# A change to a kernel

A Trainium2 kernel in Tile for eight cores. Each change is traced through the code before it is run; then its result is given, and at the end why.

## The inputs

From the reference program:

~~~python
kernel_name = 'mk_perceiver_d1_seqx_r4_db39cf'
~~~

The reference program's inputs, by name, type and shape, before any split over the cores:

~~~text
x: bfloat16 [1, 256, 1024]
ctx_4096: bfloat16 [1, 4096, 1024]
L0_xattn_Wq: bfloat16 [1024, 4096]
L0_xattn_Wk: bfloat16 [1024, 512]
L0_xattn_Wv: bfloat16 [1024, 512]
L0_xattn_Wo: bfloat16 [4096, 1024]
L0_attn_qkv_w: bfloat16 [12288, 1024]
L0_attn_out_w: bfloat16 [1024, 4096]
L0_attn_gate_w: bfloat16 [4096, 1024]
L0_attn_norm_w: bfloat16 [4096]
L0_ffn_A: bfloat16 [4, 16, 1024]
L0_ffn_B: bfloat16 [4, 1024, 16]
L0_ffn_Wr: bfloat16 [4, 1024]
~~~

## The kernel

This version passes the check below.

~~~python
import math
import numpy as np
import ml_dtypes
import concourse.bass as bass
from concourse import mybir
BF = mybir.dt.bfloat16
F32 = mybir.dt.float32
ACT = mybir.ActivationFunctionType
ALU = mybir.AluOpType
CORES = ("core_a", "core_b", "hbm")
def input_shard_spec():
    return {
        "ctx_4096": (None, CORES, None),
        "L0_xattn_Wq": (None, CORES),
        "L0_xattn_Wo": (CORES, None),
        "L0_attn_qkv_w": (CORES, None),
        "L0_attn_out_w": (None, CORES),
        "L0_attn_gate_w": (CORES, None),
        "L0_attn_norm_w": (CORES,),
    }
def _decay_table():
    H = 32
    base = 1.0 / 2.0 ** (8.0 / H)
    factor = 1.0 - 1 / (32 - 1 + 1e-05) + 1e-05
    slope = base ** (np.arange(H) + 1.0) * factor
    f = np.concatenate([np.arange(256), np.arange(128)])
    diff = f[None, :] - np.arange(128)[:, None]
    d = np.where(diff >= 0, np.exp(-slope[:, None, None] * np.maximum(diff, 0)), 0.0)
    d = d.reshape(8, 4, 128, 384).transpose(0, 2, 1, 3).reshape(8, 128, 4 * 384)
    return np.ascontiguousarray(d).astype(ml_dtypes.bfloat16)
def kernel(tc, ins, outs):
    nc = tc.nc
    x = ins["x"][0]
    ctx = ins["ctx_4096"][0]
    Wq, Wk, Wv, Wo = (ins["L0_xattn_" + n] for n in ("Wq", "Wk", "Wv", "Wo"))
    qkv_w, out_w, gate_w, norm_w = (ins["L0_attn_" + n] for n in ("qkv_w", "out_w", "gate_w", "norm_w"))
    A, B, Wr = (ins["L0_ffn_" + n] for n in ("A", "B", "Wr"))
    out = outs[0][0]
    cbf = np.zeros((128, 256), np.float32)
    cbf[:, :128] = np.eye(128)
    cbf[:, 128:] = 1.0
    cst_bf = nc.inline_tensor(cbf.astype(ml_dtypes.bfloat16), name="cst_bf")
    a = np.arange(128)
    cst_m = nc.inline_tensor(((a[:, None] % 32 == a[None, :] % 32) * 0.25).astype(np.float32), name="cst_m")
    cst_d = nc.inline_tensor(_decay_table(), name="cst_d")
    from contextlib import ExitStack
    with ExitStack() as es:
        E = es.enter_context
        pool = E(tc.sbuf_pool(name="main", bufs=1))
        pp = E(tc.sbuf_pool(name="pt", bufs=6))
        sm = E(tc.sbuf_pool(name="small", bufs=1))
        phase = ExitStack()
        bank = [phase.enter_context(tc.psum_pool(name="pa", bufs=8))]
        def T(name, shape, dt=BF, p=None, tag=None):
            return (p or pool).tile(shape, dt, name=name, tag=tag or name)
        def PT():
            return bank[0].tile([128, 1024], BF, name="t", tag="t")
        def PF():
            return bank[0].tile([128, 512], F32, name="t", tag="t")
        E(tc.manual_schedule(engines={mybir.EngineType.PE, mybir.EngineType.Activation, mybir.EngineType.DVE}))
        pid = nc.gpsimd.partition_id()
        cb = T("cb", [128, 256])
        xs = T("xs", [128, 2, 1024], tag="xs")
        cx = T("cx", [128, 4, 1024])
        wk = T("wk", [128, 8, 512])
        wv = T("wv", [128, 8, 512])
        wkg = T("wkg", [128, 8, 128])
        wvg = T("wvg", [128, 8, 128])
        wq = T("wq", [128, 8, 512])
        wo = T("wo", [128, 4, 1024])
        nat = T("nat", [128, 16, 1024])
        ow = T("ow", [128, 8, 512])
        nw = T("nw", [128, 4])
        dt_ = T("dt", [128, 4, 384])
        mm = T("mm", [128, 128], F32)
        aw = T("aw", [68, 1024])
        bnat = T("bnat", [128, 8, 64])
        xown = T("xown", [128, 256])
        cr = ctx.rearrange("(p k) c -> p k c", k=4)
        wkr = Wk.rearrange("(k p) n -> p k n", p=128)
        wvr = Wv.rearrange("(k p) n -> p k n", p=128)
        nc.sync.dma_start(out=cx[:, 0, :], in_=cr[:, 0, :])
        nc.scalar.dma_start(out=cb[:], in_=cst_bf[:, :])
        nc.sync.dma_start(out=cx[:, 1, :], in_=cr[:, 1, :])
        nc.scalar.dma_start(out=cx[:, 2, :], in_=cr[:, 2, :])
        nc.sync.dma_start(out=cx[:, 3, :], in_=cr[:, 3, :])
        nc.scalar.dma_start(out=wk[:, 0:4, :], in_=wkr[:, 0:4, :])
        nc.sync.dma_start(out=wk[:, 4:8, :], in_=wkr[:, 4:8, :])
        nc.sync.dma_start(out=xs[:], in_=x.rearrange("(p t) c -> p t c", t=2))
        for i in range(2):
            nc.sync.dma_start(out=wv[:, 4 * i : 4 * i + 4, :], in_=wvr[:, 4 * i : 4 * i + 4, :])
        nc.sync.dma_start(out=wq[:], in_=Wq.rearrange("(k p) n -> p k n", p=128))
        warm = sm.tile([128, 1], F32, name="warm")
        nc.gpsimd.memset(warm[:], 0.0)
        nc.scalar.activation(out=warm[:], in_=warm[:], func=ACT.Exp)
        g = pid // 2
        gs = nc.gpsimd.snap(g * 128)
        nc.gpsimd.tensor_copy(out=wkg[:], in_=wk[:, :, bass.ds(gs, 128)])
        nc.gpsimd.tensor_copy(out=wvg[:], in_=wv[:, :, bass.ds(gs, 128)])
        def late_loads(after):
            pid_sp = nc.sync.partition_id()
            SYNC = mybir.DependencyInfo(mybir.DependencyClass.Sync, mybir.DependencyReason.DATA)
            def late(eng, o, i):
                d = eng.dma_start(out=o, in_=i)
                tc.add_manual_dep(d.ins, after.ins.name, SYNC, reason="bulk loads behind the K/V exchange")
            qr = qkv_w.rearrange("(b p) c -> p b c", p=128)
            late(nc.sync, wo[:], Wo.rearrange("(h p) n -> p h n", p=128))
            for i in range(3):
                late(nc.sync, nat[:, 4 * i : 4 * i + 4, :], qr[:, 4 * i : 4 * i + 4, :])
            late(nc.sync, nat[:, 12:16, :], gate_w.rearrange("(b p) c -> p b c", p=128))
            late(nc.sync, ow[:], out_w.rearrange("(k p) n -> p k n", p=128))
            late(nc.sync, aw[0:64, :], A.rearrange("e r c -> (e r) c"))
            late(nc.sync, aw[64:68, :], Wr[:, :])
            late(nc.sync, mm[:], cst_m[:, :])
            for e in range(4):
                late(nc.sync, bnat[:, :, e * 16 : e * 16 + 16], B[e].rearrange("(k p) r -> p k r", p=128))
            with nc.allow_non_contiguous_dma(reason="512 gains"):
                late(nc.sync, nw[:], norm_w.rearrange("(h p) -> p h", p=128))
            late(nc.sync, dt_[:].rearrange("p h f -> p (h f)"), cst_d[bass.ds(pid_sp, 1), :, :].rearrange("o p f -> p (o f)"))
            xo = x[bass.ds(pid_sp * 32, 32), :].rearrange("(p t) (q n) -> q t p n", t=2, q=4)
            for q in range(4):
                for t in range(2):
                    late(nc.sync, xown[q * 32 + t * 16 : q * 32 + t * 16 + 16, :], xo[q, t])
        ident = cb[:, 0:128]
        ones = cb[:, 128:256]
        mhalf = T("mhalf", [128, 1], F32, sm)
        nc.gpsimd.memset(mhalf[:], -0.5)
        kb = T("kb", [128, 8, 512])
        vb = T("vb", [128, 8, 4, 128])
        kr = T("kr", [128, 8, 512])
        vr = T("vr", [128, 8, 512])
        y1 = T("y1", [128, 4, 2, 256], tag="y")
        y1r = T("y1r", [128, 8, 256])
        ho = T("ho", [128, 8, 32])
        hT = T("hT", [128, 8, 256])
        y2 = T("y2", [128, 4, 2, 256], tag="y")
        y2r = T("y2r", [128, 8, 256])
        ss = T("ss", [128, 8], F32)
        ssr = T("ssr", [128, 8], F32)
        ex = T("ex", [128, 2, 68], F32)
        exr = T("exr", [32, 8, 68], F32)
        fo = T("fo", [128, 256])
        far = T("far", [128, 8, 256])
        cc = E(
            tc.collective(
                replica_groups=[list(range(8))],
                shared_outs=[kr[:], vr[:], y1r[:], hT[:], y2r[:], ssr[:], exr[:], far[:]],
                sems=10,
            )
        )
        def xchg(k, dst, src, **kw):
            inc = cc.remote_dma_broadcast_einops(dst, src, remote_sem=cc.sems[k], **kw)
            cc.wait_inc(cc.sems[k], inc, acquire=[dst])
        def ln_rows(src, dst, n):
            st = sm.tile([128, 2, 6], F32, name="st%d" % n)
            mv = sm.tile([128, 2], F32, name="mv%d" % n)
            rs = sm.tile([128, 1], F32, name="rs%d" % n)
            for h in range(2):
                nc.vector.bn_stats(out=st[:, h, :], in_=src[:, h * 512 : h * 512 + 512])
            nc.vector.bn_aggr(out=mv[:], in_=st[:].rearrange("p a b -> p (a b)"))
            nc.vector.tensor_scalar(out=rs[:], in0=mv[:, 1:2], scalar1=1e-5, scalar2=None, op0=ALU.add)
            nc.gpsimd.tensor_tensor(out=rs[:], in0=rs[:], in1=mhalf[:], op=ALU.pow)
            nc.vector.tensor_scalar(out=dst, in0=src, scalar1=mv[:, 0:1], scalar2=rs[:], op0=ALU.subtract, op1=ALU.mult)
        xn = T("xn", [128, 2, 1024], tag="xn")
        xT = T("xT", [128, 8, 2, 128], tag="xT")
        cT = T("cT", [128, 8, 4, 128], tag="cT")
        for k in range(4):
            tp = PT()
            for j in range(8):
                nc.tensor.transpose(tp[:, j * 128 : j * 128 + 128], cx[:, k, j * 128 : j * 128 + 128], ident)
            (nc.scalar.copy if k % 2 else nc.vector.tensor_copy)(out=cT[:, :, k, :], in_=tp[:].rearrange("p (j n) -> p j n", j=8))
        ks = [PF() for _ in range(4)]
        def k_mm(gi, j):
            nc.tensor.matmul(ks[gi][:], lhsT=wk[:, j, gi * 128 : gi * 128 + 128], rhs=cT[:, j].rearrange("p k n -> p (k n)"), start=j == 0, stop=j == 7)
        for j in range(4):
            for gi in range(4):
                k_mm(gi, j)
        for gi in range(4):
            for j in range(4, 8):
                k_mm(gi, j)
            nc.vector.tensor_copy(out=kb[:, 2 * gi, :], in_=ks[gi][:])
            nc.scalar.copy(out=kb[:, 2 * gi + 1, :], in_=ks[gi][:])
        xchg(0, kr[:], kb[:], rearrange="R p S f -> S p R f")
        for t in range(2):
            ln_rows(xs[:, t, :], xn[:, t, :], t)
        vb2 = vb[:].rearrange("p (g u) k d -> p g u k d", u=2)
        def v_rows(k):
            f = PF()
            for j in range(8):
                nc.tensor.matmul(f[:], lhsT=cT[:, j, k, :], rhs=wv[:, j, :], start=j == 0, stop=j == 7)
            fv = f[:].rearrange("p (g d) -> p g d", g=4)
            nc.vector.tensor_copy(out=vb2[:, :, 0, k, :], in_=fv)
            nc.scalar.copy(out=vb2[:, :, 1, k, :], in_=fv)
        for k in range(3):
            v_rows(k)
        for t in range(2):
            tp = PT()
            for j in range(8):
                nc.tensor.transpose(tp[:, j * 128 : j * 128 + 128], xn[:, t, j * 128 : j * 128 + 128], ident)
            (nc.scalar.copy if t % 2 else nc.vector.tensor_copy)(out=xT[:, :, t, :], in_=tp[:].rearrange("p (j n) -> p j n", j=8))
        v_rows(3)
        xchg(1, vr[:], vb[:].rearrange("p s k d -> p s (k d)"), rearrange="R p S f -> S p R f")
        late_loads(cc.last_trigger)
        qT = T("qT", [128, 1024])
        for u in range(2):
            f = PF()
            for h in range(2):
                for j in range(8):
                    nc.tensor.matmul(f[:, h * 256 : h * 256 + 256], lhsT=wq[:, j, (2 * u + h) * 128 : (2 * u + h) * 128 + 128], rhs=xT[:, j].rearrange("p t n -> p (t n)"), start=j == 0, stop=j == 7)
            (nc.scalar.copy, nc.vector.tensor_copy)[u](out=qT[:, u * 512 : u * 512 + 512], in_=f[:])
        kl = T("kl", [128, 256])
        vl = T("vl", [128, 256])
        f = PF()
        for j in range(8):
            nc.tensor.matmul(f[:, 0:256], lhsT=wkg[:, j, :], rhs=xT[:, j].rearrange("p t n -> p (t n)"), start=j == 0, stop=j == 7)
        nc.vector.tensor_copy(out=kl[:], in_=f[:, 0:256])
        f = PF()
        for t in range(2):
            for j in range(8):
                nc.tensor.matmul(f[:, t * 128 : t * 128 + 128], lhsT=xT[:, j, t, :], rhs=wvg[:, j, :], start=j == 0, stop=j == 7)
        nc.vector.tensor_copy(out=vl[:], in_=f[:, 0:256])
        ktiles = [(kl, kl[:, t * 128 : t * 128 + 128], vl[:, t * 128 : t * 128 + 128]) for t in range(2)]
        for k in range(4):
            for r in range(8):
                ktiles.append((kr, kr[:, r, k * 128 : k * 128 + 128], vr[:, r, k * 128 : k * 128 + 128]))
        NK = len(ktiles)
        scale = 1.0 / math.sqrt(128.0)
        phase.close()
        phase = ExitStack()
        po = E(tc.psum_pool(name="po", bufs=1, side="right", reuse_waits="tile"))
        ps = phase.enter_context(tc.psum_pool(name="ps", bufs=3, reuse_waits="tile"))
        o = [po.tile([128, 512], F32, name="o%d" % u) for u in range(2)]
        pts = []
        acc = T("acc", [128, 2, 1024])
        def scores(j):
            s = ps.tile([128, 1024], F32, name="s", tag="s")
            for u in range(2):
                nc.tensor.matmul(s[:, u * 512 : u * 512 + 512], lhsT=ktiles[j][1], rhs=qT[:, u * 512 : u * 512 + 512], start=True, stop=True)
            p = pp.tile([128, 1024], BF, name="p", tag="p")
            nc.scalar.activation(out=p[:], in_=s[:], func=ACT.Exp, scale=scale)
            pts.append(p)
            if j < 32:
                gi, r = divmod(j, 8)
                if r == 1:
                    nc.vector.tensor_add(out=acc[:, min(gi, 1), :], in0=pts[j - 1][:], in1=p[:])
                elif r > 1:
                    nc.vector.tensor_add(out=acc[:, min(gi, 1), :], in0=acc[:, min(gi, 1), :], in1=p[:])
                    if r == 7 and 0 < gi < 3:
                        nc.vector.tensor_add(out=acc[:, 0, :], in0=acc[:, 0, :], in1=acc[:, min(gi, 1), :])
        def av(j):
            for u in range(2):
                nc.tensor.matmul(o[u][:], lhsT=ktiles[j][2], rhs=pts[j][:, u * 512 : u * 512 + 512], start=j == 0, stop=j == NK - 1)
        wT = {k: T("wT_" + k, [128, 4, 1024], tag=t) for k, t in (("q", "cx"), ("k", "cT"), ("v", "wk"), ("g", "wv"))}
        KIND = [("qkv"[b % 3], b // 3) for b in range(12)] + [("g", h) for h in range(4)]
        owT = T("owT", [128, 4, 1024], tag="vb")
        ORDER = [2, 5, 8, 11, 0, 1, 12, 3, 4, 13, 6, 7, 14, 9, 10, 15, 16, 17, 18, 19]
        def wt_block(b, cp):
            tp = PT()
            if b < 16:
                for j in range(8):
                    nc.tensor.transpose(tp[:, j * 128 : j * 128 + 128], nat[:, b, j * 128 : j * 128 + 128], ident)
                dst = wT[KIND[b][0]][:, KIND[b][1], :]
            else:
                for j in range(8):
                    nc.tensor.transpose(tp[:, j * 128 : j * 128 + 128], ow[:, j, (b - 16) * 128 : (b - 16) * 128 + 128], ident)
                dst = owT[:, b - 16, :]
            cp(out=dst, in_=tp[:])
        CP = (nc.vector.tensor_copy, nc.scalar.copy)
        oT = T("oT", [128, 4, 2, 128])
        oS = T("oS", [128, 1024])
        rl = sm.tile([128, 8], F32, name="rl")
        rb = sm.tile([128, 8], BF, name="rb")
        scores(0)
        scores(1)
        for j in range(2, NK):
            scores(j)
            av(j - 2)
        phase.close()
        phase = E(ExitStack())
        bank[0] = phase.enter_context(tc.psum_pool(name="pc", bufs=6, reuse_waits="tile"))
        l = PF()
        av(NK - 2)
        for n, src in enumerate((acc[:, 0, :], acc[:, 1, :], pts[32][:], pts[33][:])):
            for c in range(8):
                nc.tensor.matmul(l[:, n * 8 + c : n * 8 + c + 1], lhsT=src[:, c * 128 : c * 128 + 128], rhs=ones[:, 0:1], start=True, stop=True)
        av(NK - 1)
        nc.vector.tensor_reduce(out=rl[:], in_=l[:, 0:32].rearrange("p (n c) -> p c n", n=4), axis=mybir.AxisListType.X, op=ALU.add)
        with nc.allow_low_precision("weights in bf16"):
            nc.vector.reciprocal(out=rb[:], in_=rl[:])
        for u in range(2):
            nc.scalar.copy(out=oS[:, u * 512 : u * 512 + 512], in_=o[u][:])
        nblk = 0
        for u in range(2):
            R = PF()
            for c in range(4):
                nc.tensor.matmul(R[:, c * 128 : c * 128 + 128], lhsT=rb[:, 4 * u + c : 4 * u + c + 1].to_broadcast([128, 128]), rhs=ident, start=True, stop=True)
            nc.vector.tensor_mul(out=oT[:].rearrange("p h t n -> p (h t n)")[:, u * 512 : u * 512 + 512], in0=R[:], in1=oS[:, u * 512 : u * 512 + 512])
        for _ in range(2):
            wt_block(ORDER[nblk], CP[1])
            nblk += 1
        def project_and_send(lhs, w, y, yr, k):
            for u in range(2):
                for t in range(2):
                    s = PF()
                    for h in range(4):
                        nc.tensor.matmul(s[:], lhsT=lhs(h, t), rhs=w[:, h, u * 512 : u * 512 + 512], start=h == 0, stop=h == 3)
                    CP[t](out=y[:, 2 * u : 2 * u + 2, t, :], in_=s[:].rearrange("p (q n) -> p q n", q=2))
                xchg(k + u, yr[64 * u : 64 * u + 64], y[:, 2 * u : 2 * u + 2].rearrange("p q t n -> p (q t) n"), rearrange="R (S p) j n -> S (j p) R n")
        project_and_send(lambda h, t: oT[:, h, t, :], wo, y1, y1r, 2)
        for n in range(4):
            wt_block(ORDER[nblk], CP[n % 2])
            nblk += 1
        epsr = sm.tile([128, 3], F32, name="epsr")
        nc.gpsimd.memset(epsr[:], 0.0)
        nc.gpsimd.memset(epsr[:, 1:2], 1e-5)
        def row_stats(src, n):
            st = sm.tile([128, 6], F32, name="bst%d" % n)
            mv = sm.tile([128, 3], F32, name="bmv%d" % n)
            va = sm.tile([128, 1], F32, name="bva%d" % n)
            rs = sm.tile([128, 1], F32, name="brs%d" % n)
            f = PF()
            nc.tensor.matmul(f[:, 0:3], lhsT=mm[:], rhs=epsr[:], start=True, stop=False)
            nc.vector.bn_stats(out=st[:], in_=src)
            nc.vector.bn_aggr(out=mv[:, 0:2], in_=st[:])
            nc.vector.scalar_tensor_tensor(out=mv[:, 1:2], in0=mv[:, 0:1], scalar=mv[:, 0:1], in1=mv[:, 1:2], op0=ALU.mult, op1=ALU.add)
            nc.vector.tensor_scalar(out=mv[:, 2:3], in0=mv[:, 0:1], scalar1=-1.0, scalar2=None, op0=ALU.mult)
            nc.tensor.matmul(f[:, 0:3], lhsT=mm[:], rhs=mv[:], start=False, stop=True)
            nc.vector.tensor_scalar(out=va[:], in0=f[:, 0:1], scalar1=f[:, 2:3], scalar2=f[:, 1:2], op0=ALU.mult, op1=ALU.add)
            nc.gpsimd.tensor_tensor(out=rs[:], in0=va[:], in1=mhalf[:], op=ALU.pow)
            return f[:, 0:1], va, rs
        def sum_sources(yr, extra):
            f = PF()
            for r in range(8):
                nc.tensor.matmul(f[:, 0:256], lhsT=ident, rhs=yr[:, r, :], start=r == 0, stop=r == 7 and extra is None)
            if extra is not None:
                nc.tensor.matmul(f[:, 0:256], lhsT=ident, rhs=extra, start=False, stop=True)
            return f
        f = sum_sources(y1r, xown[:])
        x1 = T("x1", [128, 256], F32)
        nc.vector.tensor_copy(out=x1[:], in_=f[:, 0:256])
        me1, va1, rs1 = row_stats(x1[:], 1)
        h1 = T("h1", [128, 256])
        for n in range(3):
            wt_block(ORDER[nblk], nc.scalar.copy)
            nblk += 1
        nc.vector.tensor_scalar(out=h1[:], in0=x1[:], scalar1=me1, scalar2=rs1[:], op0=ALU.subtract, op1=ALU.mult)
        tp = PT()
        for b in range(2):
            nc.tensor.transpose(tp[:, b * 128 : b * 128 + 128], h1[:, b * 128 : b * 128 + 128], ident)
        for b in range(2):
            CP[0](
                out=ho[:].rearrange("c (q b) (p t) -> c b q t p", b=2, t=2)[:, b],
                in_=tp[:, b * 128 : b * 128 + 128].rearrange("c (q t p) -> c q t p", q=4, t=2),
            )
        xchg(4, hT[:], ho[:].rearrange("c k i -> c (k i)"), repeat="R p f -> S p R f")
        hv = hT[:].rearrange("c r (k i) -> c r k i", k=8)
        n = 0
        while nblk < 14:
            wt_block(ORDER[nblk], CP[n % 2])
            nblk += 1
            n += 1
        awm = sm.tile([68, 1], F32, name="awm")
        nc.vector.tensor_reduce(out=awm[:], in_=aw[:], axis=mybir.AxisListType.X, op=ALU.add)
        nc.vector.tensor_scalar(out=awm[:], in0=awm[:], scalar1=1.0 / 1024, scalar2=None, op0=ALU.mult)
        awc = T("awc", [68, 1024])
        nc.vector.tensor_scalar(out=awc[:], in0=aw[:], scalar1=awm[:], scalar2=None, op0=ALU.subtract)
        awT = T("awT", [128, 8, 68])
        tp = PT()
        for j in range(8):
            nc.tensor.transpose(tp[:, j * 68 : j * 68 + 68], awc[:, j * 128 : j * 128 + 128], ident[0:68, 0:68])
        nc.vector.tensor_copy(out=awT[:].rearrange("p j n -> p (j n)"), in_=tp[:, 0 : 8 * 68])
        bT = T("bT", [64, 8, 128])
        tp = PT()
        for j in range(8):
            nc.tensor.transpose(tp[0:64, j * 128 : j * 128 + 128], bnat[:, j, :], ident)
        nc.scalar.mul(out=bT[:].rearrange("p j n -> p (j n)"), in_=tp[0:64, :], mul=4.0)
        w2 = T("w2", [128, 4, 68])
        f = PF()
        for h in range(4):
            for j in range(8):
                nc.tensor.matmul(f[:, h * 68 : h * 68 + 68], lhsT=ow[:, j, h * 128 : h * 128 + 128], rhs=awT[:, j, :], start=j == 0, stop=j == 7)
        nc.vector.tensor_copy(out=w2[:].rearrange("p h n -> p (h n)"), in_=f[:, 0 : 4 * 68])
        hx = T("hx", [128, 8, 32])
        nc.gpsimd.tensor_copy(out=hx[:].rearrange("c k (t p) -> c k t p", t=2), in_=ho[:].rearrange("c k (p t) -> c k t p", t=2))
        f = PF()
        for j in range(8):
            nc.tensor.matmul(f[0:32, 0:68], lhsT=hx[:, j, :], rhs=awT[:, j, :], start=j == 0, stop=j == 7)
        sd1 = sm.tile([32, 1], F32, name="sd1")
        nc.vector.tensor_mul(out=sd1[:], in0=va1[0:32, :], in1=rs1[0:32, :])
        xa = T("xa", [32, 68], F32)
        nc.vector.tensor_scalar(out=xa[:], in0=f[0:32, 0:68], scalar1=sd1[:], scalar2=None, op0=ALU.mult)
        hc = T("hc", [128, 8, 256], tag="xn")
        nc.vector.tensor_copy(out=hc[:, 0:4, :].rearrange("c k (r i) -> c k r i", r=8), in_=hv[:, :, 0:4, :].rearrange("c r k i -> c k r i"))
        nc.gpsimd.tensor_copy(out=hc[:, 4:8, :].rearrange("c k (r i) -> c k r i", r=8), in_=hv[:, :, 4:8, :].rearrange("c r k i -> c k r i"))
        vs = T("vs", [128, 2, 512], tag="wkg")
        wv3 = wT["v"][:].rearrange("c b (k n) -> c b k n", k=8)
        def v_proj():
            for nt in range(2):
                f = PF()
                for j in range(8):
                    nc.tensor.matmul(f[:], lhsT=hc[:, j, nt * 128 : nt * 128 + 128], rhs=wv3[:, :, j, :], start=j == 0, stop=j == 7)
                nc.scalar.activation(out=vs[:, nt, :], in_=f[:], func=ACT.Silu)
        gt = T("gt", [128, 4, 256])
        GT = T("GT", [128, 4, 256], tag="wvg")
        nwh = sm.tile([128, 4], F32, name="nwh")
        nc.vector.tensor_scalar(out=nwh[:], in0=nw[:], scalar1=0.5, scalar2=None, op0=ALU.mult)
        sq = T("sq", [128, 4, 256], tag="oS")
        qk = T("qk", [128, 4, 2, 256], tag="xT")
        sT = T("sT", [128, 4, 384], tag="acc")
        def proj(b, dst):
            kind, hh = KIND[b]
            for j in range(8):
                nc.tensor.matmul(dst, lhsT=wT[kind][:, hh, j * 128 : j * 128 + 128], rhs=hv[:, :, j, :], start=j == 0, stop=j == 7)
        for h in range(4):
            s = PF()
            proj(3 * h, s[:, 0:256])
            proj(3 * h + 1, s[:, 256:512])
            nc.scalar.activation(out=qk[:, h].rearrange("p a n -> p (a n)"), in_=s[:], func=ACT.Silu)
            if h == 0:
                v_proj()
            s = PF()
            proj(12 + h, s[:, 0:256])
            nc.scalar.activation(out=gt[:, h, :], in_=s[:, 0:256], func=ACT.Tanh, scale=0.5)
            nc.vector.tensor_scalar(out=gt[:, h, :], in0=gt[:, h, :], scalar1=1.0, scalar2=nwh[:, h : h + 1], op0=ALU.add, op1=ALU.mult)
            for n in range(2 if nblk < 20 else 0):
                wt_block(ORDER[nblk], CP[0])
                nblk += 1
            f = PF()
            nc.tensor.matmul(f[:, 0:256], lhsT=qk[:, h, 1, 0:128], rhs=qk[:, h, 0, :], start=True, stop=True)
            nc.tensor.matmul(f[:, 256:384], lhsT=qk[:, h, 1, 128:256], rhs=qk[:, h, 0, 128:256], start=True, stop=True)
            nc.vector.tensor_mul(out=sT[:, h, :], in0=f[:, 0:384], in1=dt_[:, h, :])
            f = PF()
            nc.tensor.matmul(f[:, 0:256], lhsT=vs[:, 0, h * 128 : h * 128 + 128], rhs=sT[:, h, 0:256], start=True, stop=False)
            nc.tensor.matmul(f[:, 128:256], lhsT=vs[:, 1, h * 128 : h * 128 + 128], rhs=sT[:, h, 256:384], start=False, stop=True)
            nc.scalar.activation(out=sq[:, h, :], in_=f[:, 0:256], func=ACT.Square)
            nc.vector.tensor_mul(out=GT[:, h, :], in0=f[:, 0:256], in1=gt[:, h, :])
        f = PF()
        for t in range(2):
            for h in range(4):
                nc.tensor.matmul(f[:, t : t + 1], lhsT=sq[:, h, t::2], rhs=ones[:, 0:1], start=h == 0, stop=h == 3)
        for q in range(4):
            nc.vector.tensor_copy(out=ss[:, 2 * q : 2 * q + 2], in_=f[:, 0:2])
        xchg(5, ssr[:], ss[:], rearrange="R (S p) j -> S (j p) R")
        f = PF()
        for t in range(2):
            for h in range(4):
                nc.tensor.matmul(f[:, t * 68 : t * 68 + 68], lhsT=GT[:, h, t::2], rhs=w2[:, h, :], start=h == 0, stop=h == 3)
        nc.vector.tensor_copy(out=ex[:].rearrange("p t n -> p (t n)"), in_=f[:, 0:136])
        xchg(6, exr[:], ex[:], rearrange="R (S p) t n -> S (t p) R n")
        project_and_send(lambda h, t: GT[:, h, t::2], owT, y2, y2r, 7)
        rv = sm.tile([128, 1], F32, name="rv")
        nc.vector.tensor_reduce(out=rv[:], in_=ssr[:], axis=mybir.AxisListType.X, op=ALU.add)
        nc.vector.tensor_scalar(out=rv[:], in0=rv[:], scalar1=1.0 / 4096, scalar2=1e-5, op0=ALU.mult, op1=ALU.add)
        nc.gpsimd.tensor_tensor(out=rv[:], in0=rv[:], in1=mhalf[:], op=ALU.pow)
        ya = sm.tile([32, 68], F32, name="ya")
        nc.vector.tensor_reduce(out=ya[:], in_=exr[:].rearrange("p r n -> p n r"), axis=mybir.AxisListType.X, op=ALU.add)
        z = sm.tile([32, 72], F32, name="z")
        nc.gpsimd.memset(z[:, 68:72], -3.0e38)
        nc.vector.scalar_tensor_tensor(out=z[:, 0:68], in0=ya[:], scalar=rv[0:32, :], in1=xa[:], op0=ALU.mult, op1=ALU.add)
        top = sm.tile([32, 8], F32, name="top")
        nc.vector.max(out=top[:], in_=z[:, 64:72])
        mid = sm.tile([32, 1], F32, name="mid")
        nc.vector.tensor_scalar(out=mid[:], in0=top[:, 0:1], scalar1=top[:, 1:2], scalar2=0.5, op0=ALU.add, op1=ALU.mult)
        gd = sm.tile([32, 4], F32, name="gd")
        nc.vector.tensor_scalar(out=gd[:], in0=z[:, 64:68], scalar1=mid[:], scalar2=None, op0=ALU.subtract)
        mk = sm.tile([32, 4], F32, name="mk")
        nc.vector.tensor_scalar(out=mk[:], in0=z[:, 64:68], scalar1=top[:, 1:2], scalar2=0.5, op0=ALU.is_ge, op1=ALU.mult)
        mq = sm.tile([32, 64], F32, name="mq")
        nc.vector.tensor_mul(out=mq[:].rearrange("p (e r) -> p e r", e=4), in0=z[:, 0:64].rearrange("p (e r) -> p e r", e=4), in1=mk[:].unsqueeze(2).to_broadcast([32, 4, 16]))
        f = sum_sources(y2r, None)
        x2 = T("x2", [128, 256], F32)
        nc.vector.scalar_tensor_tensor(out=x2[:], in0=f[:, 0:256], scalar=rv[:], in1=x1[:], op0=ALU.mult, op1=ALU.add)
        me2, va2, rs2 = row_stats(x2[:], 2)
        nc.scalar.activation(out=gd[:], in_=gd[:], func=ACT.Tanh, scale=rs2[0:32, :])
        ge = sm.tile([32, 4], F32, name="ge")
        nc.vector.tensor_scalar(out=ge[:], in0=gd[:], scalar1=1.0, scalar2=rs2[0:32, :], op0=ALU.add, op1=ALU.mult)
        gm = sm.tile([32, 64], BF, name="gm")
        nc.vector.tensor_mul(out=gm[:].rearrange("p (e r) -> p e r", e=4), in0=mq[:].rearrange("p (e r) -> p e r", e=4), in1=ge[:].unsqueeze(2).to_broadcast([32, 4, 16]))
        tp = PT()
        nc.tensor.transpose(tp[0:64, 0:32], gm[:], ident[0:32, 0:32])
        gmT = sm.tile([64, 32], BF, name="gmT")
        nc.vector.tensor_copy(out=gmT[:], in_=tp[0:64, 0:32])
        f = PF()
        for q in range(4):
            nc.tensor.matmul(f[q * 32 : q * 32 + 32, 0:256], lhsT=gmT[:], rhs=bT[:].rearrange("p j n -> p (j n)")[:, q * 256 : q * 256 + 256], start=True, stop=True, tile_position=(0, q * 32))
        nc.vector.tensor_add(out=fo[:], in0=f[:, 0:256], in1=x2[:])
        xchg(9, far[:], fo[:], repeat="R (j p) n -> S (R p) j n", sizes={"p": 16})
        fv = far[:].rearrange("p (q t) n -> p t q n", t=2)
        ov = out.rearrange("(p t) (q n) -> p t q n", t=2, q=4)
        nc.sync.dma_start(out=ov[:, 0], in_=fv[:, 0])
        nc.scalar.dma_start(out=ov[:, 1], in_=fv[:, 1])
~~~

## The check

Each version is built for the chip and then run in the instruction-level simulator with its race detector on. The run must end, and the outputs must be finite and agree with the reference within bounds. A version can fail by a data race, a semaphore race, a deadlock, NaN or inf, wrong values, a read of memory that it has not written, or a refusal by the build. The simulator fills memory that was never written with NaN and refuses most reads of bytes that still belong to an earlier tile. Tile gives a tile its slot at its first write; tiles of one tag take their slots in the order in which the code first writes them, while other ready work may be reordered; a deadlock over slots is found when the kernel is built.

## Change 1, to the kernel above

~~~diff
--- before.py
+++ after.py
@@ -91,7 +91,12 @@
             nc.sync.dma_start(out=wv[:, 4 * i : 4 * i + 4, :], in_=wvr[:, 4 * i : 4 * i + 4, :])
         nc.sync.dma_start(out=wq[:], in_=Wq.rearrange("(k p) n -> p k n", p=128))
         warm = sm.tile([128, 1], F32, name="warm")
-        nc.gpsimd.memset(warm[:], 0.0)
+        nc.vector.memset(warm[:], 0.0)
+        wz = T("wz", [128, 512], tag="oS")
+        nc.vector.memset(wz[:], 0.0)
+        f = PF()
+        for _ in range(6):
+            nc.tensor.matmul(f[:], lhsT=wz[:, 0:128], rhs=wz[:], start=True, stop=True)
         nc.scalar.activation(out=warm[:], in_=warm[:], func=ACT.Exp)
         g = pid // 2
         gs = nc.gpsimd.snap(g * 128)
@@ -145,7 +150,7 @@
             tc.collective(
                 replica_groups=[list(range(8))],
                 shared_outs=[kr[:], vr[:], y1r[:], hT[:], y2r[:], ssr[:], exr[:], far[:]],
-                sems=10,
+                sems=11,
             )
         )
         def xchg(k, dst, src, **kw):
@@ -253,7 +258,7 @@
         wT = {k: T("wT_" + k, [128, 4, 1024], tag=t) for k, t in (("q", "cx"), ("k", "cT"), ("v", "wk"), ("g", "wv"))}
         KIND = [("qkv"[b % 3], b // 3) for b in range(12)] + [("g", h) for h in range(4)]
         owT = T("owT", [128, 4, 1024], tag="vb")
-        ORDER = [2, 5, 8, 11, 0, 1, 12, 3, 4, 13, 6, 7, 14, 9, 10, 15, 16, 17, 18, 19]
+        ORDER = [2, 5, 8, 11, 0, 1, 3, 4, 12, 6, 7, 13, 9, 10, 14, 15, 16, 17, 18, 19]
         def wt_block(b, cp):
             tp = PT()
             if b < 16:
@@ -270,50 +275,68 @@
         oS = T("oS", [128, 1024])
         rl = sm.tile([128, 8], F32, name="rl")
         rb = sm.tile([128, 8], BF, name="rb")
+        awm = sm.tile([68, 1], F32, name="awm")
+        awc = T("awc", [68, 1024])
+        nblk = 0
+        def blocks(n, cps):
+            nonlocal nblk
+            for i in range(n):
+                wt_block(ORDER[nblk], cps[i % len(cps)])
+                nblk += 1
         scores(0)
         scores(1)
         for j in range(2, NK):
             scores(j)
             av(j - 2)
-        phase.close()
-        phase = E(ExitStack())
-        bank[0] = phase.enter_context(tc.psum_pool(name="pc", bufs=6, reuse_waits="tile"))
-        l = PF()
-        av(NK - 2)
-        for n, src in enumerate((acc[:, 0, :], acc[:, 1, :], pts[32][:], pts[33][:])):
+            if j == 27:
+                nc.vector.tensor_reduce(out=awm[:], in_=aw[:], axis=mybir.AxisListType.X, op=ALU.add)
+                nc.vector.tensor_scalar(out=awm[:], in0=awm[:], scalar1=1.0 / 1024, scalar2=None, op0=ALU.mult)
+                nc.vector.tensor_scalar(out=awc[:], in0=aw[:], scalar1=awm[:], scalar2=None, op0=ALU.subtract)
+        l = ps.tile([128, 1024], F32, name="s", tag="s")
+        def row_sums(n, src):
             for c in range(8):
                 nc.tensor.matmul(l[:, n * 8 + c : n * 8 + c + 1], lhsT=src[:, c * 128 : c * 128 + 128], rhs=ones[:, 0:1], start=True, stop=True)
+        row_sums(0, acc[:, 0, :])
+        row_sums(1, acc[:, 1, :])
+        row_sums(2, pts[32][:])
+        av(NK - 2)
+        row_sums(3, pts[33][:])
         av(NK - 1)
         nc.vector.tensor_reduce(out=rl[:], in_=l[:, 0:32].rearrange("p (n c) -> p c n", n=4), axis=mybir.AxisListType.X, op=ALU.add)
         with nc.allow_low_precision("weights in bf16"):
             nc.vector.reciprocal(out=rb[:], in_=rl[:])
-        for u in range(2):
-            nc.scalar.copy(out=oS[:, u * 512 : u * 512 + 512], in_=o[u][:])
-        nblk = 0
-        for u in range(2):
+        nc.scalar.copy(out=oS[:, 0:512], in_=o[0][:])
+        nc.vector.tensor_copy(out=oS[:, 512:1024], in_=o[1][:])
+        phase.close()
+        phase = E(ExitStack())
+        bank[0] = phase.enter_context(tc.psum_pool(name="pc", bufs=6, reuse_waits="tile"))
+        for t in range(2):
             R = PF()
-            for c in range(4):
-                nc.tensor.matmul(R[:, c * 128 : c * 128 + 128], lhsT=rb[:, 4 * u + c : 4 * u + c + 1].to_broadcast([128, 128]), rhs=ident, start=True, stop=True)
-            nc.vector.tensor_mul(out=oT[:].rearrange("p h t n -> p (h t n)")[:, u * 512 : u * 512 + 512], in0=R[:], in1=oS[:, u * 512 : u * 512 + 512])
-        for _ in range(2):
-            wt_block(ORDER[nblk], CP[1])
-            nblk += 1
-        def project_and_send(lhs, w, y, yr, k):
+            for h in range(4):
+                nc.tensor.matmul(R[:, h * 128 : h * 128 + 128], lhsT=rb[:, 2 * h + t : 2 * h + t + 1].to_broadcast([128, 128]), rhs=ident, start=True, stop=True)
+            nc.vector.tensor_mul(out=oT[:, :, t, :], in0=R[:].rearrange("p (h n) -> p h n", h=4), in1=oS[:].rearrange("p (h t n) -> p h t n", h=4, t=2)[:, :, t, :])
+        blocks(1, CP[1:])
+        def project_and_send(lhs, w, y, yr, k, between=None):
             for u in range(2):
                 for t in range(2):
                     s = PF()
                     for h in range(4):
                         nc.tensor.matmul(s[:], lhsT=lhs(h, t), rhs=w[:, h, u * 512 : u * 512 + 512], start=h == 0, stop=h == 3)
                     CP[t](out=y[:, 2 * u : 2 * u + 2, t, :], in_=s[:].rearrange("p (q n) -> p q n", q=2))
+                    if between is not None and u == 0 and t == 1:
+                        between()
                 xchg(k + u, yr[64 * u : 64 * u + 64], y[:, 2 * u : 2 * u + 2].rearrange("p q t n -> p (q t) n"), rearrange="R (S p) j n -> S (j p) R n")
         project_and_send(lambda h, t: oT[:, h, t, :], wo, y1, y1r, 2)
-        for n in range(4):
-            wt_block(ORDER[nblk], CP[n % 2])
-            nblk += 1
+        awT = T("awT", [128, 8, 68])
+        tp = PT()
+        for j in range(8):
+            nc.tensor.transpose(tp[:, j * 68 : j * 68 + 68], awc[:, j * 128 : j * 128 + 128], ident[0:68, 0:68])
+        nc.vector.tensor_copy(out=awT[:].rearrange("p j n -> p (j n)"), in_=tp[:, 0 : 8 * 68])
+        blocks(3, CP[::-1])
         epsr = sm.tile([128, 3], F32, name="epsr")
         nc.gpsimd.memset(epsr[:], 0.0)
         nc.gpsimd.memset(epsr[:, 1:2], 1e-5)
-        def row_stats(src, n):
+        def row_stats(src, n, fill=(0, 0)):
             st = sm.tile([128, 6], F32, name="bst%d" % n)
             mv = sm.tile([128, 3], F32, name="bmv%d" % n)
             va = sm.tile([128, 1], F32, name="bva%d" % n)
@@ -324,9 +347,11 @@
             nc.vector.bn_aggr(out=mv[:, 0:2], in_=st[:])
             nc.vector.scalar_tensor_tensor(out=mv[:, 1:2], in0=mv[:, 0:1], scalar=mv[:, 0:1], in1=mv[:, 1:2], op0=ALU.mult, op1=ALU.add)
             nc.vector.tensor_scalar(out=mv[:, 2:3], in0=mv[:, 0:1], scalar1=-1.0, scalar2=None, op0=ALU.mult)
+            blocks(fill[0], CP[1:])
             nc.tensor.matmul(f[:, 0:3], lhsT=mm[:], rhs=mv[:], start=False, stop=True)
             nc.vector.tensor_scalar(out=va[:], in0=f[:, 0:1], scalar1=f[:, 2:3], scalar2=f[:, 1:2], op0=ALU.mult, op1=ALU.add)
             nc.gpsimd.tensor_tensor(out=rs[:], in0=va[:], in1=mhalf[:], op=ALU.pow)
+            blocks(fill[1], CP)
             return f[:, 0:1], va, rs
         def sum_sources(yr, extra):
             f = PF()
@@ -337,12 +362,9 @@
             return f
         f = sum_sources(y1r, xown[:])
         x1 = T("x1", [128, 256], F32)
-        nc.vector.tensor_copy(out=x1[:], in_=f[:, 0:256])
-        me1, va1, rs1 = row_stats(x1[:], 1)
+        nc.scalar.copy(out=x1[:], in_=f[:, 0:256])
+        me1, va1, rs1 = row_stats(f[:, 0:256], 1, fill=(2, 2))
         h1 = T("h1", [128, 256])
-        for n in range(3):
-            wt_block(ORDER[nblk], nc.scalar.copy)
-            nblk += 1
         nc.vector.tensor_scalar(out=h1[:], in0=x1[:], scalar1=me1, scalar2=rs1[:], op0=ALU.subtract, op1=ALU.mult)
         tp = PT()
         for b in range(2):
@@ -353,42 +375,10 @@
                 in_=tp[:, b * 128 : b * 128 + 128].rearrange("c (q t p) -> c q t p", q=4, t=2),
             )
         xchg(4, hT[:], ho[:].rearrange("c k i -> c (k i)"), repeat="R p f -> S p R f")
-        hv = hT[:].rearrange("c r (k i) -> c r k i", k=8)
-        n = 0
-        while nblk < 14:
-            wt_block(ORDER[nblk], CP[n % 2])
-            nblk += 1
-            n += 1
-        awm = sm.tile([68, 1], F32, name="awm")
-        nc.vector.tensor_reduce(out=awm[:], in_=aw[:], axis=mybir.AxisListType.X, op=ALU.add)
-        nc.vector.tensor_scalar(out=awm[:], in0=awm[:], scalar1=1.0 / 1024, scalar2=None, op0=ALU.mult)
-        awc = T("awc", [68, 1024])
-        nc.vector.tensor_scalar(out=awc[:], in0=aw[:], scalar1=awm[:], scalar2=None, op0=ALU.subtract)
-        awT = T("awT", [128, 8, 68])
-        tp = PT()
-        for j in range(8):
-            nc.tensor.transpose(tp[:, j * 68 : j * 68 + 68], awc[:, j * 128 : j * 128 + 128], ident[0:68, 0:68])
-        nc.vector.tensor_copy(out=awT[:].rearrange("p j n -> p (j n)"), in_=tp[:, 0 : 8 * 68])
-        bT = T("bT", [64, 8, 128])
-        tp = PT()
-        for j in range(8):
-            nc.tensor.transpose(tp[0:64, j * 128 : j * 128 + 128], bnat[:, j, :], ident)
-        nc.scalar.mul(out=bT[:].rearrange("p j n -> p (j n)"), in_=tp[0:64, :], mul=4.0)
-        w2 = T("w2", [128, 4, 68])
-        f = PF()
-        for h in range(4):
-            for j in range(8):
-                nc.tensor.matmul(f[:, h * 68 : h * 68 + 68], lhsT=ow[:, j, h * 128 : h * 128 + 128], rhs=awT[:, j, :], start=j == 0, stop=j == 7)
-        nc.vector.tensor_copy(out=w2[:].rearrange("p h n -> p (h n)"), in_=f[:, 0 : 4 * 68])
         hx = T("hx", [128, 8, 32])
         nc.gpsimd.tensor_copy(out=hx[:].rearrange("c k (t p) -> c k t p", t=2), in_=ho[:].rearrange("c k (p t) -> c k t p", t=2))
-        f = PF()
-        for j in range(8):
-            nc.tensor.matmul(f[0:32, 0:68], lhsT=hx[:, j, :], rhs=awT[:, j, :], start=j == 0, stop=j == 7)
-        sd1 = sm.tile([32, 1], F32, name="sd1")
-        nc.vector.tensor_mul(out=sd1[:], in0=va1[0:32, :], in1=rs1[0:32, :])
-        xa = T("xa", [32, 68], F32)
-        nc.vector.tensor_scalar(out=xa[:], in0=f[0:32, 0:68], scalar1=sd1[:], scalar2=None, op0=ALU.mult)
+        hv = hT[:].rearrange("c r (k i) -> c r k i", k=8)
+        blocks(6, CP[::-1])
         hc = T("hc", [128, 8, 256], tag="xn")
         nc.vector.tensor_copy(out=hc[:, 0:4, :].rearrange("c k (r i) -> c k r i", r=8), in_=hv[:, :, 0:4, :].rearrange("c r k i -> c k r i"))
         nc.gpsimd.tensor_copy(out=hc[:, 4:8, :].rearrange("c k (r i) -> c k r i", r=8), in_=hv[:, :, 4:8, :].rearrange("c r k i -> c k r i"))
@@ -411,47 +401,80 @@
             kind, hh = KIND[b]
             for j in range(8):
                 nc.tensor.matmul(dst, lhsT=wT[kind][:, hh, j * 128 : j * 128 + 128], rhs=hv[:, :, j, :], start=j == 0, stop=j == 7)
-        for h in range(4):
+        def qk_proj(h):
             s = PF()
             proj(3 * h, s[:, 0:256])
             proj(3 * h + 1, s[:, 256:512])
             nc.scalar.activation(out=qk[:, h].rearrange("p a n -> p (a n)"), in_=s[:], func=ACT.Silu)
-            if h == 0:
-                v_proj()
+        def gate(h):
             s = PF()
             proj(12 + h, s[:, 0:256])
             nc.scalar.activation(out=gt[:, h, :], in_=s[:, 0:256], func=ACT.Tanh, scale=0.5)
             nc.vector.tensor_scalar(out=gt[:, h, :], in0=gt[:, h, :], scalar1=1.0, scalar2=nwh[:, h : h + 1], op0=ALU.add, op1=ALU.mult)
-            for n in range(2 if nblk < 20 else 0):
-                wt_block(ORDER[nblk], CP[0])
-                nblk += 1
+        def decayed(h):
             f = PF()
             nc.tensor.matmul(f[:, 0:256], lhsT=qk[:, h, 1, 0:128], rhs=qk[:, h, 0, :], start=True, stop=True)
             nc.tensor.matmul(f[:, 256:384], lhsT=qk[:, h, 1, 128:256], rhs=qk[:, h, 0, 128:256], start=True, stop=True)
             nc.vector.tensor_mul(out=sT[:, h, :], in0=f[:, 0:384], in1=dt_[:, h, :])
+        def mix(h):
             f = PF()
             nc.tensor.matmul(f[:, 0:256], lhsT=vs[:, 0, h * 128 : h * 128 + 128], rhs=sT[:, h, 0:256], start=True, stop=False)
             nc.tensor.matmul(f[:, 128:256], lhsT=vs[:, 1, h * 128 : h * 128 + 128], rhs=sT[:, h, 256:384], start=False, stop=True)
             nc.scalar.activation(out=sq[:, h, :], in_=f[:, 0:256], func=ACT.Square)
             nc.vector.tensor_mul(out=GT[:, h, :], in0=f[:, 0:256], in1=gt[:, h, :])
-        f = PF()
-        for t in range(2):
-            for h in range(4):
-                nc.tensor.matmul(f[:, t : t + 1], lhsT=sq[:, h, t::2], rhs=ones[:, 0:1], start=h == 0, stop=h == 3)
-        for q in range(4):
-            nc.vector.tensor_copy(out=ss[:, 2 * q : 2 * q + 2], in_=f[:, 0:2])
-        xchg(5, ssr[:], ss[:], rearrange="R (S p) j -> S (j p) R")
+        qk_proj(0)
+        v_proj()
+        for h in range(4):
+            decayed(h)
+            if h < 3:
+                qk_proj(h + 1)
+                gate(h)
+            else:
+                gate(h)
+                blocks(20 - nblk, CP[:1])
+            mix(h)
+            if h == 2:
+                blocks(2, CP[:1])
+        def send_ss():
+            f = PF()
+            for t in range(2):
+                for h in range(4):
+                    nc.tensor.matmul(f[:, t : t + 1], lhsT=sq[:, h, t::2], rhs=ones[:, 0:1], start=h == 0, stop=h == 3)
+            nc.vector.tensor_copy(out=ss[:].rearrange("p (q t) -> p q t", q=4), in_=f[:, 0:2].unsqueeze(1).to_broadcast([128, 4, 2]))
+            xchg(5, ssr[:], ss[:], rearrange="R (S p) j -> S (j p) R")
+        project_and_send(lambda h, t: GT[:, h, t::2], owT, y2, y2r, 7, send_ss)
+        w2 = T("w2", [128, 4, 68])
+        f = PF()
+        for h in range(4):
+            for j in range(8):
+                nc.tensor.matmul(f[:, h * 68 : h * 68 + 68], lhsT=ow[:, j, h * 128 : h * 128 + 128], rhs=awT[:, j, :], start=j == 0, stop=j == 7)
+        nc.vector.tensor_copy(out=w2[:].rearrange("p h n -> p (h n)"), in_=f[:, 0 : 4 * 68])
         f = PF()
         for t in range(2):
             for h in range(4):
                 nc.tensor.matmul(f[:, t * 68 : t * 68 + 68], lhsT=GT[:, h, t::2], rhs=w2[:, h, :], start=h == 0, stop=h == 3)
         nc.vector.tensor_copy(out=ex[:].rearrange("p t n -> p (t n)"), in_=f[:, 0:136])
         xchg(6, exr[:], ex[:], rearrange="R (S p) t n -> S (t p) R n")
-        project_and_send(lambda h, t: GT[:, h, t::2], owT, y2, y2r, 7)
+        f = PF()
+        for j in range(8):
+            nc.tensor.matmul(f[0:32, 0:68], lhsT=hx[:, j, :], rhs=awT[:, j, :], start=j == 0, stop=j == 7)
+        sd1 = sm.tile([32, 1], F32, name="sd1")
+        nc.vector.tensor_mul(out=sd1[:], in0=va1[0:32, :], in1=rs1[0:32, :])
+        xa = T("xa", [32, 68], F32)
+        nc.vector.tensor_scalar(out=xa[:], in0=f[0:32, 0:68], scalar1=sd1[:], scalar2=None, op0=ALU.mult)
         rv = sm.tile([128, 1], F32, name="rv")
         nc.vector.tensor_reduce(out=rv[:], in_=ssr[:], axis=mybir.AxisListType.X, op=ALU.add)
         nc.vector.tensor_scalar(out=rv[:], in0=rv[:], scalar1=1.0 / 4096, scalar2=1e-5, op0=ALU.mult, op1=ALU.add)
         nc.gpsimd.tensor_tensor(out=rv[:], in0=rv[:], in1=mhalf[:], op=ALU.pow)
+        bT = T("bT", [64, 8, 128])
+        f = sum_sources(y2r, None)
+        x2 = T("x2", [128, 256], F32)
+        nc.vector.scalar_tensor_tensor(out=x2[:], in0=f[:, 0:256], scalar=rv[:], in1=x1[:], op0=ALU.mult, op1=ALU.add)
+        me2, va2, rs2 = row_stats(x2[:], 2)
+        tp = PT()
+        for j in range(8):
+            nc.tensor.transpose(tp[0:64, j * 128 : j * 128 + 128], bnat[:, j, :], ident)
+        nc.scalar.mul(out=bT[:].rearrange("p j n -> p (j n)"), in_=tp[0:64, :], mul=4.0)
         ya = sm.tile([32, 68], F32, name="ya")
         nc.vector.tensor_reduce(out=ya[:], in_=exr[:].rearrange("p r n -> p n r"), axis=mybir.AxisListType.X, op=ALU.add)
         z = sm.tile([32, 72], F32, name="z")
@@ -467,10 +490,6 @@
         nc.vector.tensor_scalar(out=mk[:], in0=z[:, 64:68], scalar1=top[:, 1:2], scalar2=0.5, op0=ALU.is_ge, op1=ALU.mult)
         mq = sm.tile([32, 64], F32, name="mq")
         nc.vector.tensor_mul(out=mq[:].rearrange("p (e r) -> p e r", e=4), in0=z[:, 0:64].rearrange("p (e r) -> p e r", e=4), in1=mk[:].unsqueeze(2).to_broadcast([32, 4, 16]))
-        f = sum_sources(y2r, None)
-        x2 = T("x2", [128, 256], F32)
-        nc.vector.scalar_tensor_tensor(out=x2[:], in0=f[:, 0:256], scalar=rv[:], in1=x1[:], op0=ALU.mult, op1=ALU.add)
-        me2, va2, rs2 = row_stats(x2[:], 2)
         nc.scalar.activation(out=gd[:], in_=gd[:], func=ACT.Tanh, scale=rs2[0:32, :])
         ge = sm.tile([32, 4], F32, name="ge")
         nc.vector.tensor_scalar(out=ge[:], in0=gd[:], scalar1=1.0, scalar2=rs2[0:32, :], op0=ALU.add, op1=ALU.mult)
@@ -484,8 +503,10 @@
         for q in range(4):
             nc.tensor.matmul(f[q * 32 : q * 32 + 32, 0:256], lhsT=gmT[:], rhs=bT[:].rearrange("p j n -> p (j n)")[:, q * 256 : q * 256 + 256], start=True, stop=True, tile_position=(0, q * 32))
         nc.vector.tensor_add(out=fo[:], in0=f[:, 0:256], in1=x2[:])
-        xchg(9, far[:], fo[:], repeat="R (j p) n -> S (R p) j n", sizes={"p": 16})
-        fv = far[:].rearrange("p (q t) n -> p t q n", t=2)
+        for u in range(2):
+            xchg(9 + u, far[:, 4 * u : 4 * u + 4], fo[64 * u : 64 * u + 64], repeat="R (j p) n -> S (R p) j n", sizes={"p": 16})
         ov = out.rearrange("(p t) (q n) -> p t q n", t=2, q=4)
-        nc.sync.dma_start(out=ov[:, 0], in_=fv[:, 0])
-        nc.scalar.dma_start(out=ov[:, 1], in_=fv[:, 1])
+        for u in range(2):
+            fv = far[:, 4 * u : 4 * u + 4].rearrange("p (q t) n -> p t q n", t=2)
+            for t in range(2):
+                (nc.sync, nc.scalar)[t].dma_start(out=ov[:, t, 2 * u : 2 * u + 2], in_=fv[:, t])
~~~

### Trace

1. The hunks in order.
   - Warm-up: `warm` is cleared on Vector, and a new `wz` [128,512] bf16 under tag "oS" feeds six matmuls into one `pa` bank.
   - `sems` goes from 10 to 11.
   - `ORDER` is permuted.
   - `awm`, `awc` and a counter helper `blocks` move ahead of the attention loop. The `aw` mean is taken at j == 27, and `l` becomes a `ps` tile.
   - Row sums are reordered, `oS` copies are split over two engines, and `R` is grouped by t.
   - `project_and_send` gains `between`, and `awT` moves up.
   - `row_stats` gains `fill`. `x1` is copied by Scalar, and statistics are read from PSUM.
   - The old awT/bT/w2/xa block and its `while nblk < 14` loop are removed. `blocks(6, ...)` stands instead.
   - The head loop is split into `qk_proj`, `gate`, `decayed` and `mix`, with new block counts. `ss` is sent inside the second projection.
   - The tail is reordered, and `far` is exchanged in two halves on semaphores 9 and 10.

2. Warm-up. `nc.vector.memset(wz[:], 0.0)` writes all 512 columns before the six matmuls read `wz[:, 0:128]` and `wz[:]`. The output is 512 fp32, one 2 KiB bank, each matmul with `start=True`. Nobody reads `f`, so only the release matters, and its accessors are all on TensorE. Tag "oS" is then first written by `wz`, `oS` and `sq` in code order. The 1 KiB of `wz` fits the 2 KiB slot, so there is no growth. This closes.

3. Can the `aw` reduction at j == 27 stall Vector for ever? It waits on two late loads into `aw`. Those wait on `after`, the trigger of the V exchange, which precedes the loop and needs no later Vector work. `aw` has its own tag, so its load waits for no slot. `awc` is written there and read by the transposes after the first projection. No cycle.

4. `l` in `ps`. Each `ps` tile is 4 KiB, two banks; three make six banks, plus two for `o`. At the loop's end s31, s32 and s33 hold the slots, and `l` takes one after its Exp has read it. Columns written are n * 8 + c, 0 to 31, all single-shot, and `l[:, 0:32]` is read. Could `start=True` clear an `o` accumulation? The Trainium skill's PSUM page says the clear is confined to the bank written, and `o` lies in other banks. `pts[32]` and `pts[33]` exist, since NK = 2 + 32 = 34. `phase.close()` comes after the last use of `l`. This closes.

5. Normaliser indexing. `qT` column is head * 256 + t * 128 + n, so chunk c = 2 * head + t. The new `rb[:, 2 * h + t : ...]` agrees. `R` viewed as p h n matches `oS` viewed as p (h t n) at fixed t, both [128,4,128]. VectorE takes one PSUM input. Values agree.

6. `row_stats(f[:, 0:256], ...)`: `bn_stats` reads PSUM fp32, legal for VectorE. Scalar reads the same bank for `x1`; Tile serialises two engines on one bank. Between the two matmuls of the statistics group, `blocks(fill[0], ...)` transposes into other `pc` tiles, so the group's bits stand. Live tiles: the source f, the statistics f and the passing block tiles, against six bufs, and the source is released without needing a later block. No slot cycle.

7. Which weight blocks exist when? With the new ORDER, by index: 0:2, 1:5, 2:8, 3:11, 4:0, 5:1, 6:3, 7:4, 8:12, 9:6, 10:7, 11:13, 12:9, 13:10, 14:14, 15:15, 16 to 19: the `owT` blocks. Calls before the head loop: `blocks(1, CP[1:])` gives nblk 1; `blocks(3, CP[::-1])` gives 4; `fill=(2, 2)` gives 6, then 8; `blocks(6, CP[::-1])` gives 14. So indices 0 to 13 are written: every q, k and v block, and the gate blocks 12 and 13 only. Blocks 14 and 15 are not.

8. Head loop by hand.
   - Before it: `qk_proj(0)` reads blocks 0 and 1; `v_proj` reads 2, 5, 8, 11. All written.
   - h = 0: `decayed(0)`, `qk_proj(1)` reads 3 and 4, `gate(0)` reads 12. Written.
   - h = 1: `qk_proj(2)` reads 6 and 7, `gate(1)` reads 13. Written.
   - h = 2: `qk_proj(3)` reads 9 and 10, written. Then `gate(2)` runs `proj(12 + h, s[:, 0:256])`, that is `proj(14, ...)`, whose `lhsT` is `wT["g"][:, 2, j * 128 : ...]`. Who has written it?
   - The only writer is `wt_block(14, ...)` at index 14. It is emitted by `if h == 2: blocks(2, CP[:1])`, which stands after `mix(h)`, and so after `gate(2)`.
   - h = 3: `gate(3)` reads block 15, written by then; `blocks(20 - nblk, ...)` emits 16 to 19 before `owT` is read.

9. Could reordering save the read? PE, Activation and DVE are named in `tc.manual_schedule`. In any case a dependency tracker sees the read first and the write second, so it records a write that must follow the read, not the reverse. There is no other call of `wt_block` or `blocks`; the second `row_stats` uses `fill=(0, 0)`.

10. What do those bytes hold? `wT["g"]` has tag "wv", one slot of 8 KiB. It takes that slot at its first write, block 12, which covers row 0 of the four; block 13 covers row 1. Row 2, bytes 4096 to 6143 per partition, was filled by the load of `wv` rows 4 and 5 and by nothing since. TensorE thus reads bytes that still belong to the earlier tile, which the simulator refuses. Without the refusal the gate of head 2 would be wrong.

11. Remaining places. `ss[:]` gets `f[:, 0:2].unsqueeze(1).to_broadcast([128, 4, 2])`, the same pair four times, as the old loop did. `send_ss` runs after every `mix`, so `sq` is complete. `w2`, `xa`, `bT` and `x2` each have their inputs written earlier: `awT`, `hx`, `va1`, `rs1`, `bnat`, `rv`. For `far`, 64 rows give j = 4 with p = 16, and partition q * 32 + t * 16 + p maps to j = 2q + t, so halves 4u to 4u + 3 match `ov[:, t, 2 * u : 2 * u + 2]`. Semaphore indices 0 to 10 are each used once, under `sems=11`. These close.

12. Weighing. Nothing found makes the build run out of space or form a slot cycle. The certain fault, met on every schedule, is `gate(2)` reading gate block 14 before its transpose and copy are emitted; the printed counts fix this at nblk 14. The forecast is a failure by a read of memory still holding another tile's data.

Verdict before the run: it reads memory that it has not written, or goes out of bounds (chance of passing: 3 in 100).

### Result

The version read memory that it had not written, or went out of bounds.

~~~text
concourse.bass_interp.WorkerFailure: Worker process crashed during simulation: 1 (exit code 1), 2 (exit code 1), 3 (exit code 1), 4 (exit code 1), 5 (exit code 1), 6 (exit code 1), 7 (exit code 1), 8 (exit code 1)
Worker 1 raised RuntimeError: Attempt to read data for sbuf tensor wT_g_451 (id: 58) accessed memory that's potentially conflicting with
- wv_114 (line 55, id: 10)
(The other workers' errors are in this exception's `raised`, and on stderr.)
~~~

## Trying a fix

Steps 8 and 10 found it: `wT_g_451`, tag "wv", still has bytes of `wv_114` in row 2 when `gate(2)` reads block 14. A repair must emit that block's transpose and copy before `gate(2)`. Moving the pair from h == 2 to h == 1 also covers block 15.

~~~diff
--- before.py
+++ after.py
@@ -434,5 +434,5 @@
                 blocks(20 - nblk, CP[:1])
             mix(h)
-            if h == 2:
+            if h == 1:
                 blocks(2, CP[:1])
         def send_ss():
~~~

After `mix(1)`, `nblk` goes from 14 to 16, so rows 2 and 3 of `wT["g"]` are written before `gate(2)` and `gate(3)`. `blocks(20 - nblk, CP[:1])` still emits the last four. The passing PSUM tiles need nothing later, and no space total changes. The remaining risk is a second fault in the reordered tail or the split `far` exchange, which the crash may have hidden; their indices and counts agree. Chance of passing: 90 in 100.

The patched version passed the check.

The pass confirms that emitting blocks 14 and 15 after `mix(1)` removes the refused read, and no second fault showed; the patched version was not run on a chip. The patch cures the fault by moving one `blocks` call, which emits a pair of blocks, and gives up no part of the change. No hunk was tested alone.

## Why change 1 failed

The deciding rule is that the simulator refuses most reads of bytes that still belong to an earlier tile, here one of the same tag; the stated check gives it. Before the change, block 14 stood at index 12 of `ORDER` and `while nblk < 14` emitted it ahead of the head loop. Block 15 followed at h = 0.

A chip would be harmed too, by the code: V weights would serve as gate weights for head 2 (not run).

The trace in hindsight. The forecast was right. Steps 7 and 8 decided it: the count reaching 14, and `gate(2)` standing before the call that emits block 14. Step 10 named `wv` as the earlier owner, as the message does. In step 9, "There is no other call of `wt_block` or `blocks`" stands when read as beside the calls that steps 7 and 8 list. The pass of the patched version settles the doubts of steps 3, 4, 6 and 11 in the simulator only.

To carry over. When a change spreads producer blocks through a loop by a shared counter and an order list, count the counter up to each consumer and check that the block it reads has been emitted earlier in the code.
